# A change to a kernel

A Trainium2 kernel in raw Bass. Each change is traced through the code before it is run; then its result is given, and at the end why.

## The inputs

From the reference program:

~~~python
kernel_name = 'mk_gnn_preln_d2_gnn_r8_443d4d'
~~~

The reference program's inputs, by name, type and shape:

~~~text
x: float32 [6250, 256]
src: int32 [106250]
dst: int32 [106250]
edge_attr_4: float32 [106250, 4]
edge_attr_8: float32 [106250, 8]
node_vec1: float32 [6250, 1]
L0_gnn_sc_w0: float32 [64, 64]
L0_gnn_sc_w1: float32 [64, 64]
L0_gnn_lin1_w0: float32 [64, 64]
L0_gnn_lin1_w1: float32 [64, 64]
L0_gnn_fc_w1: float32 [8, 64]
L0_gnn_fc_w2: float32 [64, 256]
L0_gnn_lin2_w00: float32 [64, 64]
L0_gnn_lin2_w01: float32 [64, 64]
L0_gnn_lin2_w10: float32 [64, 64]
L0_gnn_lin2_w11: float32 [64, 64]
L1_gnn_W1: float32 [256, 256]
L1_gnn_att_src1: float32 [4, 64]
L1_gnn_att_dst1: float32 [4, 64]
L1_gnn_b1: float32 [256]
L1_gnn_W2: float32 [256, 256]
L1_gnn_att_src2: float32 [4, 64]
L1_gnn_att_dst2: float32 [4, 64]
L1_gnn_b2: float32 [256]
~~~

## The kernel

This version passes the check below. Parts that the changes do not touch are left out, as marked.

~~~python
import math
from contextlib import ExitStack
import concourse.bass as bass
from concourse import mybir
F32 = mybir.dt.float32
I32 = mybir.dt.int32
BF16 = mybir.dt.bfloat16
ALU = mybir.AluOpType
ACT = mybir.ActivationFunctionType
AX = mybir.AxisListType
P = 128
NODES, EDGES, FEAT = 6250, 106250, 256
MUL, HEADS, HID = 64, 4, 64
# ... lines 14 to 24 left out
HEAD = HID + 1
SUMS = HEADS * HEAD
ROW = SUMS + HEADS
RING = 8
SCORED = 32
SCORED_GROUPS = SLOTS // SCORED
STEPS_IN = SCORED // 2
# ... lines 32 to 69 left out
def peeled(k, unroll):
    return isinstance(k, int) and k < unroll
# ... lines 72 to 160 left out
        s.ps = ctx.enter_context(nc.psum_tensor("ps", [P, 8, 512], F32))
# ... lines 162 to 177 left out
def prepare(nc, s, a):
# ... lines 179 to 195 left out
    def part(n, room="sums", dt=F32, shape=None):
        held = rooms[room]
        v = held[0][:, held[1]:held[1] + n]
        held[1] += n
        assert held[1] <= held[2]
        if dt is not F32:
            v = v.bitcast(dt)
        return v.rearrange(shape[0], **shape[1]) if shape else v
# ... lines 204 to 245 left out
    with nc.Block() as block:
        @block.sync
        def _(sp):
            with nc.allow_non_contiguous_dma(reason="896 words, once"):
                sp.dma_start(last_i.unsqueeze(2), a["dst_rows"].rearrange("(c p) e -> p c e", p=P)[:, :, P - 1:P]).then_inc(last_in, 16)
# ... lines 251 to 318 left out
        def _(dve):
# ... lines 320 to 324 left out
            def slots():
# ... lines 326 to 338 left out
                v.tensor_copy(oddb, odd.broadcast_to([P, P])).then_inc(oddb_ok, 1)
# ... lines 340 to 345 left out
                step(v.tensor_tensor(c3, lastd.unsqueeze(1).broadcast_to([P, 48, CHUNKS]), thr.unsqueeze(2).broadcast_to([P, 48, CHUNKS]), ALU.is_lt))
# ... lines 347 to 350 left out
                def blocks_of(n, jv, bv):
                    c3 = cmp[:, 0:n * 48].rearrange("p (j b) -> p j b", b=48)
                    step(v.tensor_tensor(c3, qb.unsqueeze(1).broadcast_to([P, n, 48]), jv.unsqueeze(2).broadcast_to([P, n, 48]), ALU.is_lt))
# ... lines 354 to 569 left out
def project(nc, s, src_of, src_ready, src_used, widths, t_ok, t_sb, mm_ok, mm_used, hT):
    def pe_tile(pe):
        def transpose(k, u):
            pe.wait_ge(src_ready, k + 1)
            if not peeled(k, 2):
# ... lines 575 to 578 left out
        def multiply(k, u):
            pe.wait_ge(t_sb, k + 1)
            if not peeled(k, 2):
# ... lines 582 to 587 left out
    def copy_t(dve, k, u):
        dve.wait_ge(t_ok, k + 1)
        if not peeled(k, 2):
# ... lines 591 to 597 left out
def conv_edges(nc, s, a):
    wt, wz, idx_ok, pre_ok, h_ok, w_ok, msg_ok, sel_ok, agg_ok, zero_ok, z_ok = (s.sem(n) for n in
        ("weights", "weights_zero", "idx_ok", "pre_ok", "h_ok", "w_ok", "msg_ok", "sel_ok", "agg_ok", "zero_ok", "z_ok"))
# ... lines 601 to 619 left out
    ps = s.ps
# ... lines 621 to 623 left out
    with nc.Block() as block:
# ... lines 625 to 652 left out
        def _(act):
# ... lines 654 to 664 left out
            def scaled(pair):
                if pair >= 3:
                    act.wait_ge(msg_ok, pair - 2)
# ... lines 668 to 687 left out
        def _(pe):
# ... lines 689 to 699 left out
            def second(pair):
                pe.wait_ge(h_ok, pair // 4 + 1)
                if pair >= 3:
                    pe.wait_ge(msg_ok, pair - 2)
                nc.tensor.matmul(ps[:, 1 + pair % 3, :], h2[pair // 4 % 2][:, pair % 4, :], w2, start=True, stop=True).then_inc(w_ok, 1)
            def collect(pair):
                pe.wait_ge(msg_ok, pair + 1)
# ... lines 707 to 723 left out
        def _(dve):
# ... lines 725 to 730 left out
            iota2 = s.iota[:, :].unsqueeze(1).broadcast_to([P, 2, P])
            def select(pair):
                if pair >= 5:
                    dve.wait_ge(agg_ok, pair - 4)
                v.tensor_tensor(sel[pair % 5], iota2, s.dst_x[:, 2 * pair:2 * pair + 2].unsqueeze(2).broadcast_to([P, 2, P]),
                                ALU.is_equal).then_inc(sel_ok, 1)
            def messages(pair):
# ... lines 738 to 744 left out
                thrice = lambda lo: w[:, :, lo:lo + 64].unsqueeze(2).broadcast_to([P, 2, 3, MUL])
# ... lines 746 to 751 left out
                v.tensor_tensor(both(m), w[:, :, 0:128].rearrange("p k (c f) -> p k c f", c=2), both(x[:, :, 0:512]), ALU.mult).then_inc(msg_ok, 1)
# ... lines 753 to 772 left out
def conv_to_gat(nc, s, a):
# ... lines 774 to 781 left out
    def part(n):
        o[0] += n
        assert o[0] <= 2 * SCORED * ROW
        return s.arena[:, o[0] - n:o[0]]
# ... lines 786 to 798 left out
    ps = s.ps
# ... lines 800 to 813 left out
    with nc.Block() as block:
        @block.sync
        def _(sp):
# ... lines 817 to 831 left out
            sp.dma_start(s.bias[:, :], a["b1"].rearrange("(o n) -> o n", o=1).broadcast_to([P, FEAT])).then_inc(q["bias_ok"], 16)
# ... lines 833 to 921 left out
        def _(dve):
# ... lines 923 to 951 left out
            def evacuate(k):
# ... lines 953 to 956 left out
                by_head = lambda t: t.rearrange("p (h f) -> p h f", h=HEADS)
                v.tensor_tensor(by_head(row[:, 0:SUMS])[:, :, 0:HID], by_head(mm[:, 0:FEAT]), by_head(s.bias[:, :]), ALU.add)
                v.tensor_copy(row[:, SUMS:ROW], mm[:, FEAT:FEAT + HEADS])
                v.tensor_copy(s.asd[:, k, :], mm[:, FEAT:FEAT + 8]).then_inc(q["mm_used"], 1)
            dve.wait_ge(q["hrow_one"], 1)
            dve.wait_ge(q["bias_ok"], 16)
            for k in range(STEPS_HERE + 1):
                if k < BLOCKS:
                    tile(k)
                if k and k - 1 < BLOCKS:
                    done = stats(k - 1)
                    if k % BATCH == 0:
                        variances(k // BATCH - 1, done)
                if k % BATCH == 1 and k > 1 and k <= BLOCKS + 1:
                    inverses(k // BATCH - 1)
                if k == 5:
                    att.place(dve)
                if 0 <= k - LAG - 1 < BLOCKS:
                    evacuate(k - LAG - 1)
class attention_weights:
    def __init__(self, nc, s, a, name, q, wT, room):
        self.nc, self.s, self.a, self.name, self.q = nc, s, a, name, q
        self.wT = wT.rearrange("p (i o) -> p i o", i=2)
        self.all = room[:, 0:528].rearrange("p (h f) -> p h f", h=2)
        self.att = room[:, 528:544].rearrange("p (h f) -> p h f", h=2)
        self.att_flat = room[:, 528:544]
    def load(self, sp):
        q, a, nc = self.q, self.a, self.nc
        sp.dma_start(self.all[:, :, 0:FEAT], a["W" + self.name].rearrange("(h p) f -> p h f", p=P)).then_inc(q["wt"], 16)
        sp.wait_ge(q["att_z"], 1)
        with nc.allow_non_contiguous_dma(reason="512 words, once"):
            for n, kind in enumerate(("src", "dst")):
                for h in range(HEADS):
                    sp.dma_start(self.att[h % 2 * 64:h % 2 * 64 + 64, h // 2, n * 4 + h:n * 4 + h + 1],
                                 a[f"att_{kind}{self.name}"][h:h + 1, :].rearrange("o c -> c o")).then_inc(q["wt"], 16)
    def multiply(self, pe):
        q, s, nc = self.q, self.s, self.nc
        pe.wait_ge(q["wt"], 16 * 9)
        for i in range(2):
            for o in range(2):
                last = nc.tensor.transpose(s.ps[:, 4, (o * 2 + i) * P:(o * 2 + i + 1) * P], self.all[:, i, o * P:(o + 1) * P], s.ident[:, :])
        last.then_inc(q["prep_t"], 1)
        pe.wait_ge(q["prep_sb"], 1)
        for i in range(2):
            for o in range(2):
                last = nc.tensor.matmul(s.ps[:, 5, i * 8:i * 8 + 8], self.wT[:, o, i * P:(i + 1) * P], self.att[:, o, :], start=(o == 0), stop=(o == 1))
        last.then_inc(q["prep_mm"], 1)
        pe.wait_ge(q["prep_ok"], 1)
    def place(self, dve):
        q, s, v = self.q, self.s, self.nc.vector
        v.memset(self.att_flat, 0.0).then_inc(q["att_z"], 1)
        dve.wait_ge(q["prep_t"], 1)
        v.tensor_copy(self.wT.rearrange("p i o -> p (i o)"), s.ps[:, 4, :]).then_inc(q["prep_sb"], 1)
        dve.wait_ge(q["prep_mm"], 1)
        v.tensor_copy(self.all[:, :, FEAT:FEAT + 8], s.ps[:, 5, 0:16].rearrange("p (h f) -> p h f", h=2)).then_inc(q["prep_ok"], 1)
def gat_edges(nc, s, h_rows):
    idx_ok, parts_ok, hot_ok, look_ok, own_ok, asc_ok, tr_ok, scan_ok, max_ok, maxT_ok = (s.sem(n) for n in
        ("idx_ok", "parts_ok", "hot_ok", "look_ok", "own_ok", "asc_ok", "tr_ok", "scan_ok", "max_ok", "maxT_ok"))
    diff_ok, ex_ok, tail_ok, fall_ok, f_ok, f1_ok, scale_ok, factor_ok, zero_ok = (s.sem(n) for n in
        ("diff_ok", "ex_ok", "tail_ok", "fall_ok", "f_ok", "f1_ok", "scale_ok", "factor_ok", "zero_ok"))
    abs_ok, sel_ok, msg_ok, agg_ok, z_ok, dv, up_ok = (s.sem(n) for n in
        ("abs_ok", "sel_ok", "msg_ok", "agg_ok", "z_ok", "dve_step", "up_ok"))
    seg_in, lin_in, lo_in = ([s.sem(n) for _ in range(2)] for n in ("seg_in", "lin_in", "lo_in"))
    turns = [(SCORED_GROUPS + 1 - u) // 2 for u in range(2)]
    got = s.swdge("got_h", 2, [t * SCORED * 16 for t in turns])
    ring = s.big_ring
    o = [0]
    def part(n, dt=F32):
        v = s.aux[:, o[0]:o[0] + n]
        o[0] += n
        return v if dt is F32 else v.bitcast(dt)
    sel = part(SELS * 2 * P).rearrange("p (b k n) -> p b k n", b=SELS, k=2)
    away = part(2 * 2 * P).rearrange("p (b k n) -> p b k n", b=2, k=2)
    hot = part(HALF * P, BF16).rearrange("p (u e) -> p u e", u=2)
    lo_bc = part(HALF * P, BF16).rearrange("p (u e) -> p u e", u=2)
    seg = part(2 * 4 * P).rearrange("p (u t e) -> p u t e", u=2, t=4)
    parts = part(BLOCKS * 8 * PARTS // 2, BF16).rearrange("p (k q n) -> p k q n", q=PARTS, n=8)
    parts_flat = parts.rearrange("p k q n -> p (k q n)")
    rest = part(BLOCKS * 8).rearrange("p (k n) -> p k n", n=8)
    wide = part(BLOCKS * 8).rearrange("p (k n) -> p k n", n=8)
    x4 = part(4 * P).rearrange("p (t n) -> p t n", t=4)
    x3, ad, looked_up = x4[:, 0:3, :], x4[:, 3, :], x4[:, 2:4, :].rearrange("p t (h s) -> p (t h) s", s=SCORED)
    w3 = part(3 * P).rearrange("p (t n) -> p t n", t=3)
# ... lines 1040 to 1046 stand in the diff
    chain_f, chain_b = (part(SCORED) for _ in range(2))
    prev, fresh = part(1), part(1)
    fall, f1, fe = (part(HEADS)[0:1, :] for _ in range(3))
    assert o[0] <= BLOCKS * FEAT
    heads = lambda t: t.rearrange("p (h s) -> p h s", h=HEADS)
    at0 = lambda t: heads(t)[:, :, 0]
    ps = s.ps
    bank = [0, 1, 6, 7]
# ... lines 1055 to 1060 stand in the diff
    with nc.Block() as block:
        @block.gpsimd
        def _(pool):
            def gather(g, u):
                pool_wait(pool, s, idx_ok, g + 1)
                for n in range(SCORED):
                    if n % 2 == 0 and not peeled(g, 2):
                        pool_wait(pool, s, agg_ok, (g - 2) * STEPS_IN + n // 2 + 1)
                    pool.indirect_dma_start(out=ring[:, u * SCORED + n, :], out_offset=None, in_=h_rows,
                                            in_offset=bass.IndirectOffsetOnAxis(ap=s.idx[:, u, n:n + 1], axis=0)).then_inc(got[u][0], 16)
            run_all(SCORED_GROUPS, 2, gather)
        @block.sync
        def _(sp):
            lo_lines = s.lo_rows.rearrange("(t k) e -> t (k e)", k=HALF)
            def load(g, u):
                for i in range(2):
                    if not (isinstance(g, int) and g == 0):
                        sp.wait_ge(hot_ok, (g - 1) * 2 + i + 1)
                    sp.dma_start(lo_bc[:, i, :], lo_lines[bass.ds(g * 2 + i, 1), :].broadcast_to([P, HALF * P])).then_inc(lo_in[i], 16)
                if not peeled(g, 2):
                    sp.wait_ge(max_ok, g - 1)
                for h in range(HEADS):
                    sp.dma_start(seg[h * SCORED:(h + 1) * SCORED, u, :, :].rearrange("p t e -> p (t e)"),
                                 s.seg_rows[bass.ds(g * SCORED, SCORED), :]).then_inc(seg_in[u], 16)
                if not peeled(g, 2):
                    sp.wait_ge(f1_ok, g - 1)
                sp.dma_start(lin[:, u, :, :].rearrange("p t n -> p (t n)"), s.line_rows[bass.ds(g, 1), :].broadcast_to([P, 6 * SCORED])).then_inc(lin_in[u], 16)
            run_all(SCORED_GROUPS, 2, load)
        @block.scalar
        def _(act):
            def stage(g, u):
                nc.scalar.activation(s.idx[:, u, :], s.src_x[:, bass.ds(g * SCORED, SCORED)], ACT.Copy).then_inc(idx_ok, 1)
            def source(g, u, more):
                act.wait_ge(got[u][0], ((g - u) * 8 + 16) * SCORED + got[u][1])
                if not (isinstance(g, int) and g == 0):
                    act.wait_ge(fall_ok, g)
                nc.scalar.activation(heads(x3[:, 1, :]), ring[:, u * SCORED:(u + 1) * SCORED, SUMS:ROW].rearrange("p s h -> p h s"), ACT.Copy).then_inc(asc_ok, 1)
                if more:
                    stage(g + 2, u)
            def exps(g, u):
                act.wait_ge(diff_ok, g + 1)
                if not peeled(g, 2):
                    act.wait_ge(msg_ok, (g - 1) * STEPS_IN)
                nc.scalar.activation(ex[:, u, :], diff, ACT.Exp).then_inc(ex_ok, 1)
            def falls(g, u):
                act.wait_ge(fall_ok, g + 1)
                nc.scalar.activation(fe, fall, ACT.Exp).then_inc(f_ok, 1)
            def distance(g, q):
                pair = g * STEPS_IN + q
                if not (isinstance(g, int) and g == 0 and q < 2):
                    act.wait_ge(sel_ok, pair - 1)
                for k in range(2):
                    last = nc.scalar.activation(away[:, q % 2, k, :], s.iota[:, :], ACT.Abs, scale=-1.0, bias=s.dst_x[:, bass.ds(pair * 2 + k, 1)])
                last.then_inc(abs_ok, 1)
            def select(g, q):
                pair = g * STEPS_IN + q
                act.wait_ge(abs_ok, pair + 1)
                if not (isinstance(g, int) and g == 0 and q < SELS):
                    act.wait_ge(agg_ok, pair - SELS + 1)
                nc.scalar.activation(sel[:, q % SELS, :, :].rearrange("p k n -> p (k n)"),
                                     away[:, q % 2, :, :].rearrange("p k n -> p (k n)"), ACT.Relu, scale=-1.0, bias=1.0).then_inc(sel_ok, 1)
            def ahead(g, q, n):
                return (g, q + n) if q + n < STEPS_IN else (g + 1, q + n - STEPS_IN)
            def group(g, u, final=False, more=True):
                for q in range(STEPS_IN):
                    if not (final and q + 4 >= STEPS_IN):
                        distance(*ahead(g, q, 4))
                    if not (final and q + 3 >= STEPS_IN):
                        select(*ahead(g, q, 3))
                    if not final:
                        if q == 7:
                            source(g + 1, 1 - u, more)
                        if q == 13:
                            exps(g + 1, 1 - u)
                            falls(g + 1, 1 - u)
            stage(0, 0)
            stage(1, 1)
            for q in range(4):
                distance(0, q)
                if q:
                    select(0, q - 1)
            source(0, 0, True)
            exps(0, 0)
            falls(0, 0)
            run_all(last_group - 2, 2, group)
            group(last_group - 2, (last_group - 2) % 2, more=True)
            group(last_group - 1, (last_group - 1) % 2, more=False)
            group(last_group, last_group % 2, final=True)
        @block.tensor
        def _(pe):
            t = nc.tensor
            block_of = blocks_of_pairs(nc, s, pe, mybir.EngineType.PE)
            pe.wait_ge(parts_ok, 1)
            def look_up(g, u, q):
                pair = g * STEPS_IN + q
                i = q // (HALF // 2)
                block = block_of(pair)
                pe.wait_ge(hot_ok, g * 2 + i + 1)
                if q % (HALF // 2) == 0 and g > 0:
                    pe.wait_ge(own_ok, (g - 1) * 2 + i + 1)
                for k in range(2):
                    n = (2 * q + k) % HALF
                    last = t.matmul(looked[i][:, n * WIDE:(n + 1) * WIDE], hot[:, i, n * P:(n + 1) * P],
                                    parts_flat[:, bass.ds(block * WIDE, WIDE)], start=True, stop=True)
                last.then_inc(look_ok, 1)
            def source(g):
                pe.wait_ge(asc_ok, g + 1)
                if not (isinstance(g, int) and g == 0):
                    pe.wait_ge(scan_ok, g)
                t.transpose(scT, x3[:, 1, :], s.ident[:, :]).then_inc(tr_ok, 1)
            def maxima(g):
                pe.wait_ge(max_ok, g + 1)
                if not (isinstance(g, int) and g == 0):
                    pe.wait_ge(fall_ok, g)
                t.transpose(max_ps, seg_max, s.ident[:, :])
                t.transpose(row_ps, linesT[:, 0, 0:1], s.ident[:, :]).then_inc(maxT_ok, 1)
            def scale(g):
                pe.wait_ge(f1_ok, g + 1)
                pe.wait_ge(sel_ok, g * STEPS_IN + 1)
                t.matmul(scale_ps, sel[0:1, 0, 0, :], f1, start=True, stop=True).then_inc(scale_ok, 1)
            def collect(g, u, q):
                pair = g * STEPS_IN + q
                pe.wait_ge(msg_ok, pair + 1)
                pe.wait_ge(sel_ok, pair + 1)
                if not (isinstance(g, int) and g == 0 and q < 4):
                    pe.wait_ge(z_ok, g * ADDS + 1 + q - 3 if q >= 4 else (g - 1) * ADDS + 1 + q - 3 + STEPS_IN)
                for k in range(2):
                    last = t.matmul(ps[:, bank[q % 4], 0:ROW], sel[:, q % SELS, k, :], ring[:, u * SCORED + 2 * q + k, :], start=(k == 0), stop=(k == 1))
                last.then_inc(agg_ok, 1)
            def group(g, u, final=False):
                scale(g)
                for q in range(STEPS_IN):
                    if not final and q == 8:
                        source(g + 1)
                    if not final and q == 11:
                        maxima(g + 1)
                    collect(g, u, q)
                    if not final:
                        if 0 <= q - 1 < STEPS_IN // 2:
                            look_up(g + 1, 1 - u, 2 * (q - 1))
                            look_up(g + 1, 1 - u, 2 * (q - 1) + 1)
            for q in range(STEPS_IN):
                look_up(0, 0, q)
            source(0)
            maxima(0)
            run_all(last_group, 2, group)
            group(last_group, last_group % 2, True)
        @block.vector
        def _(dve):
            v = nc.vector
            block_of = blocks_of_pairs(nc, s, dve, mybir.EngineType.DVE)
            step = Chain(dve, up_ok)
            chain = Chain(dve, dv, CHAINED)
            def one_hot(g, i):
                dve.wait_ge(lo_in[i], g * 16 + 16)
                if not (isinstance(g, int) and g == 0):
                    dve.wait_ge(look_ok, (g - 1) * STEPS_IN + (i + 1) * (STEPS_IN // 2))
                v.tensor_scalar(hot[:, i, :], lo_bc[:, i, :], s.p_f[:, :], None, ALU.is_equal).then_inc(hot_ok, 1)
            def own(g, i):
                dve.wait_ge(look_ok, g * STEPS_IN + (i + 1) * (STEPS_IN // 2))
                found = looked[i].rearrange("p (s w n) -> p n s w", w=PARTS, n=8)
                v.tensor_reduce(looked_up[:, :, i * HALF:(i + 1) * HALF], found, AX.X, ALU.add).then_inc(own_ok, 1)
            def scans(g, u):
                chain.begin(g)
                dve.wait_ge(seg_in[u], (g - u) * 32 + 64)
                dve.wait_ge(tr_ok, g + 1)
                v.tensor_tensor_scan(run_f[:, ::-1], seg[:, u, 0, :], scT, -BIG, ALU.add, ALU.max).then_inc(scan_ok, 1)
                dve.wait_ge(scan_ok, g + 1)
                chain(v.tensor_tensor_scan(run_b[:, ::-1], seg[:, u, 1, ::-1], run_f, -BIG, ALU.add, ALU.max))
            def carry(g, u):
                A, B, C, D, E = (lin[:, u, n, :] for n in range(5))
                first, back = ends[:, 0, :], ends[:, 1, :]
                dve.wait_ge(lin_in[u], (g - u) * 8 + 16)
                v.tensor_tensor(lines[:, 0, 0:1], prev, C[:, 0:1], ALU.add)
                v.tensor_tensor(fresh, prev, E[:, 0:1], ALU.add)
                chain(v.transpose(ends, runs[:, :, 0:SCORED]))
                v.tensor_tensor(first[:, 0:1], first[:, 0:1], fresh, ALU.max)
                chain(v.tensor_tensor_scan(chain_b[:, ::-1], B[:, ::-1], back[:, ::-1], -BIG, ALU.add, ALU.max))
                v.tensor_tensor(lines[:, 1, 0:SCORED - 1], chain_b[:, 1:SCORED], D[:, 0:SCORED - 1], ALU.add)
                chain(v.tensor_tensor_scan(chain_f, A, first, -BIG, ALU.add, ALU.max))
                v.tensor_copy(prev, chain_f[:, SCORED - 1:SCORED])
                chain(v.tensor_tensor(lines[:, 0, 1:SCORED], chain_f[:, 0:SCORED - 1], C[:, 1:SCORED], ALU.add))
                if not (isinstance(g, int) and g == 0):
                    dve.wait_ge(maxT_ok, g)
                chain(v.transpose(linesT, lines))
            def maxima(g, u):
                chain(v.scalar_tensor_tensor(seg_m, seg[:, u, 2, :], linesT[:, 0, 0:1], run_b, ALU.add, ALU.max))
                v.scalar_tensor_tensor(seg_max, seg[:, u, 3, :], linesT[:, 1, 0:1], seg_m, ALU.add, ALU.max).then_inc(max_ok, 1)
            def edges(g, u):
                dve.wait_ge(maxT_ok, g + 1)
                dve.wait_ge(own_ok, 2 * g + 2)
                dve.wait_ge(asc_ok, g + 1)
                chain(v.tensor_tensor(x3[:, 0, :], max_ps, x3[:, 2, :], ALU.max))
                chain(v.tensor_tensor(w3, x3, ad.unsqueeze(1).broadcast_to([P, 3, P]), ALU.add))
                flat = w3.rearrange("p t n -> p (t n)")
                chain(v.scalar_tensor_tensor(flat, flat, 0.2, flat, ALU.mult, ALU.max))
                if not (isinstance(g, int) and g == 0):
                    dve.wait_ge(ex_ok, g)
                v.tensor_tensor(diff, w3[:, 1, :], w3[:, 0, :], ALU.subtract).then_inc(diff_ok, 1)
                v.tensor_tensor(rise, w3[:, 0, :], w3[:, 2, :], ALU.subtract)
                chain(v.tensor_tensor(fall, at0(row_ps), at0(x3[0:1, 2, :]), ALU.max))
                ends = s.last_x[:, bass.ds(g * SCORED, SCORED)].unsqueeze(1).broadcast_to([P, HEADS, SCORED])
                v.tensor_tensor(ring[:, u * SCORED:(u + 1) * SCORED, SUMS:ROW].rearrange("p s h -> p h s"), heads(rise), ends, ALU.mult).then_inc(tail_ok, 1)
                chain(v.tensor_tensor(fall, fall, at0(ad[0:1, :]), ALU.add))
                chain(v.scalar_tensor_tensor(fall, fall, 0.2, fall, ALU.mult, ALU.max))
                v.tensor_tensor(fall, fall, at0(w3[0:1, 0, :]), ALU.subtract).then_inc(fall_ok, 1)
                assert chain.n == CHAINED
            def fallen(g, u):
                dve.wait_ge(f_ok, g + 1)
                v.scalar_tensor_tensor(f1, fe, -1.0, lin[0:1, u, 5, 0:1].broadcast_to([1, HEADS]), ALU.add, ALU.mult).then_inc(f1_ok, 1)
            def rescale(g):
                block = block_of(g * STEPS_IN)
                dve.wait_ge(scale_ok, g + 1)
                v.tensor_scalar(factor, scale_ps, 1.0, None, ALU.add).then_inc(factor_ok, 1)
                dve.wait_ge(factor_ok, g + 1)
                if not (isinstance(g, int) and g == 0):
                    dve.wait_ge(z_ok, g * ADDS)
                dst = s.sums[:, bass.ds(block * ROW, SUMS)].rearrange("p (h f) -> p h f", h=HEADS)
                v.tensor_tensor(dst, dst, factor.unsqueeze(2).broadcast_to([P, HEADS, HEAD]), ALU.mult).then_inc(z_ok, 1)
            def message(g, u, q):
                if q == 0:
                    dve.wait_ge(ex_ok, g + 1)
                    dve.wait_ge(tail_ok, g + 1)
                r = u * SCORED + 2 * q
                rows = ring[:, r:r + 2, 0:SUMS].rearrange("p k (h f) -> p k h f", h=HEADS)
                e = heads(ex[:, u, :])[:, :, 2 * q:2 * q + 2].rearrange("p h k -> p k h").unsqueeze(3).broadcast_to([P, 2, HEADS, HEAD])
                v.tensor_tensor(rows, rows, e, ALU.mult).then_inc(msg_ok, 1)
            def add(g, q):
                pair = g * STEPS_IN + q
                block = block_of(pair)
                dve.wait_ge(agg_ok, pair + 1)
                dve.wait_ge(z_ok, g * ADDS + 1 + q)
                dst = s.sums[:, bass.ds(block * ROW, ROW)]
                v.tensor_tensor(dst, ps[:, bank[q % 4], 0:ROW], dst, ALU.add).then_inc(z_ok, 1)
            def group(g, u, final=False):
                for q in range(STEPS_IN):
                    if q + 2 < STEPS_IN:
                        message(g, u, q + 2)
                    elif not final:
                        message(g + 1, 1 - u, q + 2 - STEPS_IN)
                    if q == 0:
                        if not (isinstance(g, int) and g == 0):
                            add(g - 1, STEPS_IN - 1)
                        rescale(g)
                    else:
                        add(g, q - 1)
                    if not final:
                        n = {0: 0, 2: 1}.get(q)
                        if n is not None:
                            one_hot(g + 1, n)
                        if q in (7, 10):
                            own(g + 1, 0 if q == 7 else 1)
                        for piece in {9: (scans, carry, maxima), 12: (edges,), 14: (fallen,)}.get(q, ()):
                            piece(g + 1, 1 - u)
            step(v.tensor_copy(parts[:, :, 0, :], s.asd[:, :, :]))
            step(v.tensor_copy(wide, parts[:, :, 0, :]))
            step(v.tensor_tensor(rest, s.asd[:, :, :], wide, ALU.subtract))
            step(v.tensor_copy(parts[:, :, 1, :], rest))
            step(v.tensor_copy(wide, parts[:, :, 1, :]))
            step(v.tensor_tensor(rest, rest, wide, ALU.subtract))
            v.tensor_copy(parts[:, :, 2, :], rest).then_inc(parts_ok, 1)
            for i in range(2):
                one_hot(0, i)
            v.memset(prev, -BIG)
            v.memset(lines[:, 1, SCORED - 1:SCORED], -BIG)
            v.memset(s.sums, 0.0).then_inc(zero_ok, 1)
            dve.wait_ge(zero_ok, 1)
            for i in range(2):
                own(0, i)
            for piece in (scans, carry, maxima, edges, fallen):
                piece(0, 0)
            for q in range(2):
                message(0, 0, q)
            run_all(last_group, 2, group)
            group(last_group, last_group % 2, True)
            add(last_group, STEPS_IN - 1)
def own_shares(nc, s, exp_ok, sums_ok, room):
    own, share, rec = (room[:, n * BLOCKS * HEADS:(n + 1) * BLOCKS * HEADS].rearrange("p (k h) -> p k h", h=HEADS) for n in range(3))
    sums = s.sums.rearrange("p (k f) -> p k f", f=ROW)
    total = sums[:, :, 0:SUMS].rearrange("p k (h f) -> p k h f", h=HEADS)[:, :, :, HID]
    def on_act(act):
        nc.scalar.activation(own, sums[:, :, SUMS:ROW], ACT.Exp, scale=-1.0).then_inc(exp_ok, 1)
    def on_dve(dve):
        v = nc.vector
        step = Chain(dve, sums_ok)
        dve.wait_ge(exp_ok, 1)
        step(v.tensor_tensor(rec, total, own, ALU.add))
        step(v.reciprocal(rec, rec))
        step(v.tensor_tensor(share, own, rec, ALU.mult))
    return on_act, on_dve, share, rec
def gat_between(nc, s, a):
    names = "wt prep_t prep_sb prep_mm prep_ok att_z own_exp shared bias_ok own_t x_mul x_ok neg_ok exp_ok in_ok tr_ok tr_sb mm_ok mm_used one_ok hrow_ok small_ok"
    q = {n: s.sem(n) for n in names.split()}
    B = 8
    loaded, stored = ([s.sem(n) for _ in range(B)] for n in ("own_rows", "h_stored"))
    rooms = {"arena": [s.arena, 0], "aux": [s.aux, 0]}
    def part(n, room="arena"):
        held = rooms[room]
        held[1] += n
        return held[0][:, held[1] - n:held[1]]
    many = lambda n, room: part(B * n, room).rearrange("p (u f) -> p u f", u=B)
    hself, hrow, t, x, neg = (many(n, "arena") for n in (ROW, ROW, FEAT, FEAT, FEAT))
    e, hc, hT = (many(FEAT, "aux") for _ in range(3))
    hT = hT.rearrange("p u (h n) -> p u h n", h=2)
    w = attention_weights(nc, s, a, "2", q, part(512), part(544))
    own_act, own_dve, share, rec = own_shares(nc, s, q["own_exp"], q["shared"], part(3 * BLOCKS * HEADS))
    ps = s.ps
    by_head = lambda r: r.rearrange("p (h f) -> p h f", h=HEADS)
    feats = lambda r: by_head(r[:, 0:SUMS])[:, :, 0:HID]
    def wide(t, k):
        return t[:, bass.ds(k, 1), :].rearrange("p o h -> p (o h)").unsqueeze(2).broadcast_to([P, HEADS, HID])
    with nc.Block() as block:
        @block.sync
        def _(sp):
            w.load(sp)
            sp.dma_start(s.bias[:, :], a["b2"].rearrange("(o n) -> o n", o=1).broadcast_to([P, FEAT])).then_inc(q["bias_ok"], 16)
            def load(k, u):
                if not peeled(k, B):
                    sp.wait_ge(q["own_t"], k - B + 1)
                sp.dma_start(hself[:, u, :], s.h_rows[0][bass.ds(k * P, P), :]).then_inc(loaded[u], 16)
            def store(k, u):
                sp.wait_ge(q["mm_used"], k + 1)
                sp.dma_start(s.h_rows[1][bass.ds(k * P, P), :], hrow[:, u, :]).then_inc(stored[u], 16)
            run_stages(sp, BLOCKS, B, [load] + [lambda k, u: None] * 11 + [store])
            for u in range(B):
                sp.wait_ge(stored[u], 16 * ((BLOCKS + B - 1 - u) // B))
        @block.gpsimd
        def _(pool):
            pool.wait_ge(q["shared"], 3)
            def own(k, u):
                pool.wait_ge(loaded[u], (k - u) * (16 // B) + 16)
                if not peeled(k, B):
# ... lines 1393 to 1396 left out
        def _(act):
# ... lines 1398 to 1401 left out
            def exp(k, u):
                act.wait_ge(q["neg_ok"], k + 1)
                if not peeled(k, B):
                    act.wait_ge(q["in_ok"], k - B + 1)
                nc.scalar.activation(e[:, u, :], neg[:, u, :], ACT.Exp, scale=-1.0).then_inc(q["exp_ok"], 1)
            def copy_t(k, u):
                act.wait_ge(q["tr_ok"], k + 1)
                if not peeled(k, B):
                    act.wait_ge(q["mm_ok"], k - B + 1)
                nc.scalar.activation(hT[:, u, :, :].rearrange("p h n -> p (h n)"), ps[:, u % 4, 0:FEAT], ACT.Copy).then_inc(q["tr_sb"], 1)
            def evacuate(k, u):
                act.wait_ge(q["mm_ok"], k + 1)
                act.wait_ge(q["hrow_ok"], 1)
                if not peeled(k, B):
                    act.wait_ge(stored[u], (k - u) * (16 // B))
                nc.scalar.activation(hrow[:, u, SUMS:ROW], ps[:, 4 + u % 4, FEAT:FEAT + HEADS], ACT.Copy)
# ... lines 1418 to 1420 left out
        def _(pe):
            w.multiply(pe)
            def transpose(k, u):
                pe.wait_ge(q["in_ok"], k + 1)
                if not peeled(k, 4):
# ... lines 1426 to 1429 left out
            def multiply(k, u):
                pe.wait_ge(q["tr_sb"], k + 1)
                if not peeled(k, 4):
# ... lines 1433 to 1438 left out
        def _(dve):
# ... lines 1440 to 1444 left out
            def divide(k, u):
                if not peeled(k, B):
# ... lines 1447 to 1453 left out
            def elu(k, u):
                dve.wait_ge(q["exp_ok"], k + 1)
                if not peeled(k, B):
# ... lines 1457 to 1463 left out
def gat_out(nc, s, a, out):
# ... lines 1465 to 1469 left out
    def part(n):
        v = s.arena[:, o[0]:o[0] + n]
        o[0] += n
        return v
# ... lines 1474 to 1476 left out
    own_act, own_dve, share, rec = own_shares(nc, s, q["own_exp"], q["shared"], part(3 * BLOCKS * HEADS))
    by_head = lambda r: r.rearrange("p (h f) -> p h f", h=HEADS)
    feats = lambda r: by_head(r[:, 0:SUMS])[:, :, 0:HID]
    def wide(t, k):
        return t[:, bass.ds(k, 1), :].rearrange("p o h -> p (o h)").unsqueeze(2).broadcast_to([P, HEADS, HID])
    with nc.Block() as block:
        @block.sync
        def _(sp):
            def load(k, u):
                if not peeled(k, B):
                    sp.wait_ge(q["own_t"], k - B + 1)
                sp.dma_start(hself[:, u, :], s.h_rows[1][bass.ds(k * P, P), :]).then_inc(loaded[u], 16)
            def residual(k, u):
                if not peeled(k, B):
# ... lines 1491 to 1494 left out
        def _(pool):
            pool.wait_ge(q["shared"], 3)
            def own(k, u):
                pool.wait_ge(loaded[u], (k - u) * (16 // B) + 16)
                if not peeled(k, B):
# ... lines 1500 to 1503 left out
        def _(act):
            own_act(act)
            act.wait_ge(q["shared"], 3)
            def divide(k, u):
                if not peeled(k, B):
                    act.wait_ge(q["elu_ok"], k - B + 1)
                sums = by_head(s.sums[:, bass.ds(k * ROW, SUMS)])
                for h in range(HEADS):
# ... lines 1512 to 1517 left out
            def exp(k, u):
                act.wait_ge(q["neg_ok"], k + 1)
                if not peeled(k, B):
                    act.wait_ge(q["elu_ok"], k - B + 1)
                nc.scalar.activation(e[:, u, :], neg[:, u, :], ACT.Exp, scale=-1.0).then_inc(q["exp_ok"], 1)
# ... lines 1523 to 1530 left out
        def _(dve):
# ... lines 1532 to 1537 left out
            def elu(k, u):
                dve.wait_ge(q["exp_ok"], k + 1)
                if not peeled(k, B):
# ... lines 1541 to 1585 left out
~~~

## The check

Each version is built for the chip and then run in the instruction-level simulator with its race detector on. The run must end, and the outputs must be finite and agree with the reference within bounds. A version can fail by a data race, a semaphore race, a deadlock, NaN or inf, wrong values, a read of memory that it has not written, or a refusal by the build. The simulator fills memory that was never written with NaN and refuses most reads of bytes that still belong to an earlier tile.

## Change 1, to the kernel above

~~~diff
--- before.py
+++ after.py
@@ -1040,7 +1040,6 @@
     seg_m, seg_max, diff, rise = (part(P) for _ in range(4))
     runs = part(2 * P).rearrange("p (t n) -> p t n", t=2)
     run_f, run_b = runs[:, 0, :], runs[:, 1, :]
-    ex = part(2 * P).rearrange("p (u n) -> p u n", u=2)
     factor = part(HEADS)
     lin = part(2 * 6 * SCORED).rearrange("p (u t n) -> p u t n", u=2, t=6)
     ends, lines, linesT = (part(2 * SCORED).rearrange("p (t n) -> p t n", t=2) for _ in range(3))
@@ -1055,6 +1054,7 @@
     WIDE = 8 * PARTS
     looked = [ps[:, b, 0:HALF * WIDE] for b in (2, 4)]
     scT, scale_ps, max_ps, row_ps = ps[:, 3, 0:P], ps[:, 3, P:P + HEADS], ps[:, 5, 0:P], ps[0:1, 5, P:2 * P]
+    ex = ps[:, 5, 2 * P:4 * P].rearrange("p (u n) -> p u n", u=2)
     ADDS = STEPS_IN + 1
     CHAINED = 13
     last_group = SCORED_GROUPS - 1
~~~

### Trace

1. Hunk 1 removes `ex` from the SBUF room `s.aux`: 256 fp32 words fewer, so `factor`, `lin`, `ends`, `lines`, `linesT`, `chain_f`, `chain_b`, `prev`, `fresh`, `fall`, `f1`, `fe` start 256 words lower. Hunk 2 defines `ex` in PSUM bank 5, columns 256 to 511, shaped [128, 2, 128]. Bank 5 also holds `max_ps` (columns 0 to 127) and `row_ps` (partition 0, columns 128 to 255). No semaphore changes.

2. SBUF side. The total shrinks, so `assert o[0] <= BLOCKS * FEAT` still holds. The later parts are cut in sequence and stay disjoint. `prev` and `lines[:, 1, SCORED - 1:SCORED]` keep their memsets under their own names.

3. Legality. `ex` takes bytes 1024 to 2047 of the bank: inside it, clear of `max_ps` and `row_ps`. The writer is `nc.scalar.activation(ex[:, u, :], diff, ACT.Exp)`, an fp32 ScalarE write to PSUM, which is legal. The reader is `v.tensor_tensor(rows, rows, e, ALU.mult)` in `message`; `rows` is SBUF, so `e` is the single PSUM input that VectorE may take. GpSimd and the DMAs never name `ex`. `message` waits `ex_ok >= g + 1` at `q == 0`, so slot `u` is written before its first read.

4. Accesses to bank 5 in `gat_edges`: TensorE writes in `maxima(g)`, VectorE reads `max_ps` and `row_ps` in `edges`, and now ScalarE writes in `exps` and VectorE reads in every `message`. The Trainium skill, page "PSUM — Partial Sum Buffer", states that two engines on one bank and quadrant at once collide even on disjoint columns, with wrong reads and dropped writes. `ex` and `max_ps` span all four quadrants. Each engine pair therefore needs an order.

5. TensorE write against ScalarE write. `exps(g)` waits `diff_ok >= g + 1`, which follows `dve.wait_ge(maxT_ok, g + 1)` in `edges`, so it comes after `maxima(g)`. `maxima(g + 1)` stands at q = 11 of group g, behind `collect(g, u, 10)`, whose `msg_ok` wait implies `message(g, u, 0)` and so `ex_ok >= g + 1`. That chain closes this pair.

6. Prologue, g = 0: is the write `exps(0, 0)` ordered against VectorE's reads of bank 5? It waits only `diff_ok >= 1`; `peeled(0, 2)` skips the `msg_ok` wait. In `edges`, `diff` carries `.then_inc(diff_ok, 1)`, and two instructions later comes `v.tensor_tensor(fall, at0(row_ps), at0(x3[0:1, 2, :]), ALU.max)`, a read of bank 5, quadrant 0. No `ex_ok` wait precedes it at g = 0, and for later groups the wait is `ex_ok >= g`, the previous write. ScalarE waits for `fall_ok` only in `falls`, after `exps`. Both instructions are released by the same `diff` and nothing orders them. This repeats in every group.

7. Steady loop, TensorE against VectorE. In group 0, `maxima(1)` waits `max_ok >= 2` and `fall_ok >= 1`. VectorE raises `max_ok` to 2 at q = 9, and its next instruction is `message(0, 0, 12)` at q = 10, reading `ex[:, 0, :]` in bank 5 with no wait. The two transposes into `max_ps` and `row_ps` become free at the same point, given `collect(0, 0, 10)`. VectorE first waits `maxT_ok >= 2` in `edges(1, 1)` at q = 12, after messages 12, 13 and 14. At q = 11, `add(0, 10)` waits only for `collect` 10, which precedes `maxima(1)`. Message 14 at q = 12 follows `add(0, 10)` alone. Three reads are unordered against the TensorE write.

8. Steady loop, ScalarE against VectorE messages. `exps(1, 1)` at q = 13 waits `diff_ok >= 2`, raised at VectorE's q = 12. VectorE then issues `message(0, 0, 15)` at q = 13, reading slot 0 while ScalarE may write slot 1, same bank. For g = 2, `msg_ok >= 16` covers only group 0, the earlier user of that slot; group 1's message 15 is left open. The wait protects bytes, not the bank. The last loop group behaves alike; the `final` group has no writer.

9. Other checks. No wait or increment count changes, so no cycle appears. The transposes clear written-bits over bank 5 but leave data, so `ex` survives them and no matmul accumulates there. `blocks_of_pairs`, `Chain` and `run_all` are left out.

10. Weighing. Operands are legal, byte ranges are disjoint and every byte-level dependency on `ex` is still ordered. The bank-level order is missing on every schedule: first in the prologue (step 6), then in each group (steps 7 and 8). The Trainium skill does not say at what granularity the race detector checks, which leaves a pass possible if it goes by address only. The forecast is a PSUM bank conflict on bank 5, first between `exps(0, 0)` and the `row_ps` read.

Verdict before the run: it fails with a data race (chance of passing: 7 in 100).

### Result

The version failed with a data race.

~~~text
PsumBankConflict: PSUM bank conflict (core 0): Activation WRITE(ps) and the earlier DVE READ(ps) both use PSUM bank 5, partitions 0-31, and nothing orders them: the earlier instruction is DVE instruction #4076 and engine Activation is only synchronized with DVE instructions through #4074.
Prior Instruction I-53029 : DVE TensorTensor out=[dt.float32@z_set+10338:[[25480, 1], [1, 4]]] in=[dt.float32@ps_set+2688:[[4096, 1], [32, 4]], dt.float32@z_set+8284:[[25480, 1], [32, 4]]] op=AluOpType.max  update:S[dve_step_2]++1
Current Instruction I-41198 : ACT Activation wait:S[diff_ok_1]>=1 out=[dt.float32@ps_set+2816:[[4096, 128], [1, 128]]] in=[dt.float32@z_set+9180:[[25480, 128], [1, 128]], 0, 1, 0] func=ActivationFunctionType.Exp  update:S[ex_ok_1]++1
~~~

## Trying a fix

Step 6 found this: Activation WRITE is `exps(0, 0)`, released by `diff_ok_1` through DVE #4074; DVE READ #4076 is the `row_ps` maximum, both in bank 5. A repair must separate `ex` from `max_ps` and `row_ps`, and close step 8's order against the last messages.

~~~diff
--- before.py
+++ after.py
@@ -1054,5 +1054,5 @@
     WIDE = 8 * PARTS
     looked = [ps[:, b, 0:HALF * WIDE] for b in (2, 4)]
-    scT, scale_ps, max_ps, row_ps = ps[:, 3, 0:P], ps[:, 3, P:P + HEADS], ps[:, 5, 0:P], ps[0:1, 5, P:2 * P]
+    scT, scale_ps, max_ps, row_ps = ps[:, 3, 0:P], ps[:, 3, P:P + HEADS], ps[:, 3, 2 * P:3 * P], ps[0:1, 3, 3 * P:4 * P]
     ex = ps[:, 5, 2 * P:4 * P].rearrange("p (u n) -> p u n", u=2)
     ADDS = STEPS_IN + 1
@@ -1100,6 +1100,6 @@
             def exps(g, u):
                 act.wait_ge(diff_ok, g + 1)
-                if not peeled(g, 2):
-                    act.wait_ge(msg_ok, (g - 1) * STEPS_IN)
+                if not (isinstance(g, int) and g == 0):
+                    act.wait_ge(msg_ok, g * STEPS_IN)
                 nc.scalar.activation(ex[:, u, :], diff, ACT.Exp).then_inc(ex_ok, 1)
             def falls(g, u):
~~~

Bank 5 keeps only `ex`; the stronger `msg_ok` wait orders each write after message 15, which VectorE issues before needing the new `ex_ok`, so no cycle appears. Bank 3 now takes every small transpose: `tr_ok`, `max_ok`, `maxT_ok`, `f1_ok`, `scale_ok` and the `z_ok` wait of `collect` alternate its writes and reads. Its columns are disjoint and nothing accumulates across calls. The left-out loop helpers remain the main risk, a small one. Chance of passing: 91 in 100.

The patched version passed the check.

The run confirms that the moved tiles in bank 3 and the `msg_ok` wait pass together; neither hunk was tested alone, and the patched version was not run on a chip. The patch cures the fault and keeps `ex` in PSUM. It gives up an overlap that the two slots allowed: `exps` of a group can no longer run beside the last messages of the group before. The try says that a repair must separate `ex` from `max_ps` and `row_ps`. That is too strict: waits could also order the accesses inside bank 5, such as `fall_ok >= g + 1` in `exps` and a `msg_ok` wait in TensorE's `maxima`, beside the stronger `msg_ok` wait. That form was not run.

## Why change 1 failed

The rule is that two engines on one PSUM bank and 32-partition quadrant need an order even when their columns are disjoint. The Trainium skill, "PSUM — Partial Sum Buffer", states it, and the checker applies it. In the original kernel `ex` lay in SBUF, so ScalarE never touched bank 5 in `gat_edges`, and waits that protected only the bytes of `ex` were enough.

A chip would be harmed when the two overlap: that page reports a collision error and mostly wrong data for the read, while a write colliding only with a read landed intact.

The trace in hindsight. The forecast was right, and step 6, which decided it, named the pair that the run stopped on. One sentence of step 6 is too wide: ScalarE also waits for `fall_ok` in `source`, with `act.wait_ge(fall_ok, g)`. That value belongs to the previous group, so it does not order `exps(g)` after group g's `row_ps` read, and the finding stands. Step 6 also says that `diff` releases both instructions. It releases only `exps`; VectorE reaches the `row_ps` read in program order, and the message shows no wait on it. The result settles step 10's doubt: for two engines in PSUM, the checker goes by bank and quadrant, not by address. The conflicts of steps 7 and 8 were not reached, since the check stopped earlier. The patched version has neither: TensorE no longer writes bank 5 in `gat_edges`, and `msg_ok >= g * STEPS_IN` covers the previous group's message 15. Steps 7 and 8 assume that the left-out `run_all` visits groups in order.

To carry over. When a buffer moves into free columns of a PSUM bank already in use, list every engine's access to that bank and check each cross-engine pair that shares a 32-partition quadrant of it for a semaphore order. Include the instructions that follow the one whose increment releases the new writer.
